# A change to a kernel

A Trainium2 kernel in raw Bass. Each change is traced through the code before it is run; then its result is given, and at the end why.

## The inputs

From the reference program:

~~~python
kernel_name = 'mk_decoder_preln_d4_seqx_r8_54ed21'
~~~

The reference program's inputs, by name, type and shape:

~~~text
x: float32 [4, 256, 256]
ctx_2048: float32 [4, 256, 256]
L0_attn_Wq: float32 [256, 512]
L0_attn_Wk: float32 [256, 256]
L0_attn_Wv: float32 [256, 256]
L0_attn_Wo: float32 [512, 256]
L0_ffn_up_kernel: float32 [256, 1024]
L0_ffn_up_bias: float32 [1024]
L0_ffn_down_kernel: float32 [1024, 256]
L0_ffn_down_bias: float32 [256]
L1_attn_ln1_g: float32 [256]
L1_attn_ln1_b: float32 [256]
L1_attn_ln2_g: float32 [256]
L1_attn_ln2_b: float32 [256]
L1_attn_tm_w: float32 [256]
L1_attn_tm_u: float32 [256]
L1_attn_tm_mu_r: float32 [256]
L1_attn_tm_mu_k: float32 [256]
L1_attn_tm_mu_v: float32 [256]
L1_attn_tm_Wr: float32 [256, 256]
L1_attn_tm_Wk: float32 [256, 256]
L1_attn_tm_Wv: float32 [256, 256]
L1_attn_tm_Wout: float32 [256, 256]
L1_attn_cm_mu_r: float32 [256]
L1_attn_cm_mu_k: float32 [256]
L1_attn_cm_Wr: float32 [256, 256]
L1_attn_cm_Wk: float32 [256, 256]
L1_attn_cm_Wv: float32 [256, 256]
L1_xattn_gamma: float32 []
L1_ffn_down_w: float32 [256, 128]
L1_ffn_down_b: float32 [128]
L1_ffn_up_w: float32 [128, 256]
L1_ffn_up_b: float32 [256]
L1_ffn_router_w: float32 [256, 8]
L1_ffn_router_b: float32 [8]
L1_ffn_shared_w1: float32 [128, 128]
L1_ffn_shared_b1: float32 [128]
L1_ffn_shared_w2: float32 [128, 128]
L1_ffn_shared_b2: float32 [128]
L1_ffn_core_w: float32 [256, 256]
L1_ffn_core_b: float32 [256]
L1_ffn_e0_w1: float32 [128, 128]
L1_ffn_e0_b1: float32 [128]
L1_ffn_e0_w2: float32 [128, 128]
L1_ffn_e0_b2: float32 [128]
L1_ffn_e1_w1: float32 [128, 256]
L1_ffn_e1_b1: float32 [256]
L1_ffn_e1_w2: float32 [256, 128]
L1_ffn_e1_b2: float32 [128]
L1_ffn_e2_w1: float32 [128, 384]
L1_ffn_e2_b1: float32 [384]
L1_ffn_e2_w2: float32 [384, 128]
L1_ffn_e2_b2: float32 [128]
L1_ffn_e3_w1: float32 [128, 512]
L1_ffn_e3_b1: float32 [512]
L1_ffn_e3_w2: float32 [512, 128]
L1_ffn_e3_b2: float32 [128]
L1_ffn_e4_w1: float32 [128, 128]
L1_ffn_e4_b1: float32 [128]
L1_ffn_e4_w2: float32 [128, 128]
L1_ffn_e4_b2: float32 [128]
L1_ffn_e5_w1: float32 [128, 256]
L1_ffn_e5_b1: float32 [256]
L1_ffn_e5_w2: float32 [256, 128]
L1_ffn_e5_b2: float32 [128]
L1_ffn_e6_w1: float32 [128, 384]
L1_ffn_e6_b1: float32 [384]
L1_ffn_e6_w2: float32 [384, 128]
L1_ffn_e6_b2: float32 [128]
L1_ffn_e7_w1: float32 [128, 512]
L1_ffn_e7_b1: float32 [512]
L1_ffn_e7_w2: float32 [512, 128]
L1_ffn_e7_b2: float32 [128]
L2_attn_wq: float32 [256, 256]
L2_attn_wk: float32 [256, 64]
L2_attn_wv: float32 [256, 64]
L2_attn_wo: float32 [256, 256]
L2_ffn_router_w: float32 [16, 256]
L2_ffn_w_gate: float32 [16, 256, 176]
L2_ffn_w_up: float32 [16, 256, 176]
L2_ffn_w_down: float32 [16, 176, 256]
L2_ffn_sh_gate: float32 [256, 704]
L2_ffn_sh_up: float32 [256, 704]
L2_ffn_sh_down: float32 [704, 256]
L2_ffn_sh_gate_w: float32 [256, 1]
L3_attn_wq: float32 [256, 256]
L3_attn_wk: float32 [256, 64]
L3_attn_wv: float32 [256, 64]
L3_attn_wo: float32 [256, 256]
L3_xattn_w: float32 [256]
L3_xattn_u: float32 [256]
L3_ffn_W_up: float32 [1024, 256]
L3_ffn_W_gate: float32 [1024, 256]
L3_ffn_W_down: float32 [256, 1024]
~~~

## The kernel

This version passes the check below. Parts that the changes do not touch are left out, as marked.

~~~python
from contextlib import ExitStack
import numpy as np
import concourse.bass as bass
from concourse import mybir
F32 = mybir.dt.float32
BF16 = mybir.dt.bfloat16
U32 = mybir.dt.uint32
ALU = mybir.AluOpType
ACT = mybir.ActivationFunctionType
AX = mybir.AxisListType.X
P = 128
B, T, D = 4, 256, 256
TT = B * T // P
KD = D // P
CH = 512
NCH = B * T // CH
TPC = CH // P
# ... lines 18 to 31 left out
B_SIZES = {"down": KD * P, "up": D, "router": KD * E1, "sh1": P, "sh2": P, "core": KD * D,
# ... lines 33 to 40 left out
R_SIZES = {"b_dn0": D, "b_up1": D, "b_core": D, "b_router": E1, "gamma": 1}
# ... lines 42 to 96 left out
def build_decoder(nc, x, ctx, wa, wb, wl, w2f, vec, rowv, const, out):
    es = ExitStack()
    def sb(name, shape, dt=F32):
        return es.enter_context(nc.sbuf_tensor(name, shape, dt))
    def sem(name):
        return es.enter_context(nc.semaphore(name))
    X = sb("X", [P, TT, D])
    H = sb("H", [P, TT, D])
    HT = sb("HT", [P, KD, B * T])
    CX = sb("CX", [P, TT, D])
    CXT = sb("CXT", [P, KD, B * T])
# ... lines 108 to 114 left out
    WB = wb_store.enter_context(nc.sbuf_tensor("WB", [P, B_N], F32))
    PS = es.enter_context(nc.psum_tensor("PS", [P, 8, 512], F32))
    gate_rows = nc.dram_tensor("gate_rows", [E2 + 1, B * T], F32, kind="Internal").ap()
    q_parts, k_parts = (nc.dram_tensor(x, [3, D, B * T], BF16, kind="Internal").ap() for x in ("q_parts", "k_parts"))
    xq_parts, xk_parts = (nc.dram_tensor(x, [3, TT * P, D], BF16, kind="Internal").ap() for x in ("xq_parts", "xk_parts"))
# ... lines 120 to 127 left out
    rv = lambda name: part(ROW, R_AT, name)
    cst = lambda name, k=None: part(CST, C_AT, name, k)
    ident = cst("ident")
    def tok(a):
        return a.rearrange("b (h p) d -> p (b h) d", p=P)
    names = ["x_in0", "x_in1", "ctx_in", "const_in", "a_in", "b_in", "late_in", "ctx_turned", "ctx_copied", "masks_made",
             "stats", "moments", "std", "rstd", "normed", "turned", "turned_out",
             "q_staged", "k_staged", "v_staged", "scores", "row_max", "bias", "exps", "turn_a", "turn_b",
             "copied_a", "copied_b", "pv", "den_inv", "heads_out", "head_tmp", "masked",
# ... lines 137 to 143 stand in the diff
    def link(eng, ins, name):
        done[name] += 1
        ins.then_inc(S[name], 1)
        eng.wait_ge(S[name], done[name])
    def load_all():
        with nc.Block() as block:
            @block.sync
            def _(sp):
                half = TT // 2
# ... lines 153 to 163 left out
    def turn_context():
        with nc.Block() as block:
# ... lines 166 to 179 left out
            def _(act):
                for g in range(TT // 2):
                    act.wait_ge(S["ctx_turned"], g + 1)
                    act.activation(CXT[:, :, g * 256:(g + 1) * 256],
                                   PS[:, g, :].rearrange("p (k n) -> p k n", k=KD), ACT.Copy)
    def layernorm(src, dst, dstT=None, gain=None, shift=None, first=False, rows=None, pre=None, split=None):
        with ExitStack() as st:
            tag = str(nc.next_id())
            stats = st.enter_context(nc.sbuf_tensor("stats" + tag, [P, TT, 6], F32))
            mom = st.enter_context(nc.sbuf_tensor("mom" + tag, [P, TT, 2], F32))
            std = st.enter_context(nc.sbuf_tensor("std" + tag, [P, TT], F32))
            rstd = st.enter_context(nc.sbuf_tensor("rstd" + tag, [P, TT], F32))
# ... lines 192 to 194 left out
            with nc.Block() as block:
                @block.vector
                def _(dve):
                    def measure(g):
# ... lines 199 to 204 left out
                        for t in (2 * g, 2 * g + 1):
                            dve.bn_stats(stats[:, t, :], src[:, t, :]).then_inc(S["stats"], 1)
# ... lines 207 to 209 left out
                    def apply(g):
# ... lines 211 to 213 left out
                        for t in (2 * g, 2 * g + 1):
                            dve.tensor_scalar(dst[:, t, :], src[:, t, :], mom[:, t, 0:1], rstd[:, t:t + 1],
                                              ALU.subtract, ALU.mult).then_inc(S["normed"], 1)
# ... lines 217 to 222 left out
                def _(act):
# ... lines 224 to 229 left out
                    def copy(g):
                        act.wait_ge(S["turned"], d["turned"] + g + 1)
                        src_ps = PS[:, tbank(g), :].rearrange("p (k n) -> p k n", k=KD)
                        if gain is None:
                            act.activation(dstT(slice(0, KD), g), src_ps, ACT.Copy)
# ... lines 235 to 238 left out
                    def high(g):
                        act.wait_ge(S["normed"], d["normed"] + 2 * g + 2)
                        act.activation(split[0][:, g, 0], dst[:, 2 * g:2 * g + 2, :], ACT.Copy).then_inc(S["part_h"], 1)
                    def middle(g):
                        act.wait_ge(S["rest"], d["rest"] + g + 1)
                        act.activation(split[0][:, g, 1], split[1][:, g], ACT.Copy).then_inc(S["part_m"], 1)
                    for g in range(NG + 2):
                        if g < NG:
                            root(g)
                        if split is not None and 1 <= g <= NG:
                            high(g - 1)
                        if split is not None and g >= 2:
# ... lines 251 to 253 left out
                if split is not None:
                    @block.gpsimd
                    def _(pool):
                        def low(g):
                            pool.wait_ge(S["part_m"], d["part_m"] + g + 1)
                            pool.tensor_tensor(split[0][:, g, 2], split[1][:, g], split[0][:, g, 1], ALU.subtract
                                               ).then_inc(S["part_l"], 1)
                        for g in range(NG + 1):
                            if g < NG:
                                pool.wait_ge(S["part_h"], d["part_h"] + g + 1)
                                pool.tensor_tensor(split[1][:, g], dst[:, 2 * g:2 * g + 2, :], split[0][:, g, 0], ALU.subtract
                                                   ).then_inc(S["rest"], 1)
# ... lines 266 to 268 left out
                    def _(sp):
                        for g in range(NG):
                            split[2](sp, g, d)
                if dstT is not None or rows is not None:
                    @block.tensor
                    def _(pe):
                        def product(g):
                            lhs, rhs, nk = rows
                            for t in (2 * g, 2 * g + 1):
                                for k in range(nk):
                                    last = pe.matmul(PS[:, t, 0:D], lhs(k, t), rhs(k), start=k == 0, stop=k == nk - 1)
                                last.then_inc(S["o_proj"], 1)
                        def turn(g):
# ... lines 282 to 284 left out
                            for k in range(KD):
                                for j in range(2):
                                    last = pe.transpose(PS[:, tbank(g), k * 256 + j * P:k * 256 + (j + 1) * P],
                                                        dst[:, 2 * g + j, k * P:(k + 1) * P], ident)
# ... lines 289 to 294 left out
            for n, k in (("stats", TT), ("moments", TT), ("std", NG), ("rstd", NG), ("normed", TT),
                         ("turned", NG if dstT is not None else 0), ("o_proj", TT if rows is not None else 0),
                         *((n, NG if split is not None else 0) for n in ("part_h", "rest", "part_m", "part_l"))):
                done[n] += k
    def add_product(dst):
        def pre(dve, g):
            v = dst[:, 2 * g:2 * g + 2, :]
            link(dve, dve.tensor_tensor(v, v, PS[:, 2 * g:2 * g + 2, 0:D], ALU.add), "dve_chain")
# ... lines 303 to 311 left out
    def attention(hd, units, causal, scale, q_of, k_of, v_of, out_of, softcap=None, gamma=None,
# ... lines 313 to 318 left out
        with ExitStack() as st:
            def tmp(name, shape, dt=F32):
                return st.enter_context(nc.sbuf_tensor(name + tag, shape, dt))
# ... lines 322 to 325 left out
            PR = tmp("PR", [P, 2, 2, 512])
            PT = tmp("PT", [P, 2, 2, 512])
# ... lines 328 to 345 left out
            def batches(eng, body):
                body(0, False, True)
                with eng.Fori(1, B - 1) as bb:
                    body(bb, False)
                body(B - 1, True)
            with nc.Block() as block:
# ... lines 352 to 386 left out
                def _(pe):
# ... lines 388 to 428 left out
                    def product(bb, i):
# ... lines 430 to 438 left out
                        for n in range(2):
                            for what in range(2):
                                for h in range(2):
# ... lines 442 to 444 left out
                                    src = PT[:, i % 2, h, T:width] if n else PT[:, i % 2, h, 0:T]
                                    lhs = VM[:, u % 2, n, quad, 32 * s:32 * s + 32] if what == 0 else cols[:, quad, :]
                                    last = pe.matmul(bank[at:at + 32, what * T + lo:what * T + T], lhs, src,
# ... lines 448 to 466 left out
                def _(dve):
# ... lines 468 to 494 left out
                    def normalise(bb, u):
# ... lines 496 to 500 left out
                        dst, add = out_of(bb, u)
                        to = dst if add is None else OU[:, u % 2, :]
                        for lo in (0, P // 2):
                            hi = P // 2 - lo
                            ins = dve.tensor_tensor(to[lo:lo + P // 2], bank[lo:lo + P // 2, 0:T],
                                                    DI[hi:hi + P // 2, u % 2, :], ALU.mult)
                        ins.then_inc(S["heads_out"], 1)
                        if add is not None:
                            dve.wait_ge(S["heads_out"], U + (3 + d["heads_out"]))
                            dve.scalar_tensor_tensor(dst, OU[:, u % 2, :], 1.0 if gamma is None else gamma, dst,
# ... lines 511 to 527 left out
                def _(act):
                    act.nop().then_inc(S["copied_b"], 1)
                    act.nop().then_inc(S["exps"], 2)
                    def exps(bb, i):
# ... lines 532 to 534 left out
                        if softcap is not None:
                            act.wait_ge(S["scores"], G + (1 + 2 * npair + d["scores"]))
                            for m in range(2):
                                n = P * (m + 1) if causal else T
                                v = PR[:, pr, :, m * T:m * T + n]
                                ins = act.activation(v, PS[:, 2 * pr:2 * pr + 2, m * T:m * T + n], ACT.Tanh, scale=scale / softcap)
                                if m == 1:
                                    ins.then_inc(S["exps"], 1)
                            act.wait_ge(S["exps"], G + (3 + d["exps"]))
                            for m in range(2):
                                n = P * (m + 1) if causal else T
                                v = PR[:, pr, :, m * T:m * T + n]
                                ins = act.activation(v, v, ACT.Exp, scale=softcap)
                            ins.then_inc(S["bias"], 1)
                            return
                        act.wait_ge(S["bias"], G + (1 + d["bias"]))
                        for h in range(2):
                            for m in range(2):
                                n = P * (m + 1) if causal else T
                                ins = act.activation(PR[:, pr, h, m * T:m * T + n], PS[:, 2 * pr + h, m * T:m * T + n],
                                                     ACT.Exp, bias=NB[:, pr, 2 * h + m:2 * h + m + 1], scale=scale)
                        ins.then_inc(S["exps"], 1)
                    def copy(bb, i):
# ... lines 558 to 560 left out
                        act.activation(PT[:, i % 2, 1, 0:width], PS[:, 5, 0:width], ACT.Copy).then_inc(S["copied_b"], 1)
# ... lines 562 to 574 left out
                            ("exps", n + 2), ("turn_a", n), ("turn_b", n + 2), ("copied_a", n + 1),
                            ("copied_b", n + 1), ("pv", n + 2 * npair), ("den_inv", B * units),
                            ("heads_out", B * units + 2), ("masked", n if softcap is not None else 0)):
                done[name] += k
    def project(w, nq, hd, QT, KT, V, arrived=None, split=None, first=None):
        d = dict(done)
        cos = cst(f"cos{hd}", 1)
        sin = cst(f"sin{hd}", 1)
        nchunk = CH // T
        work = [(w["q"], w["qp"], QT, j, c) for j in range(nq) for c in range(NCH)]
# ... lines 585 to 598 stand in the diff
                    if arrived is not None:
                        pe.wait_ge(*arrived)
                    for n, (a, ap, _, j, c) in enumerate(work):
                        if n >= 2:
                            pe.wait_ge(S["rope_sin"], d["rope_sin"] + n - 1)
                        for half, wt in enumerate((a, ap)):
                            for k in range(KD):
                                last = pe.matmul(PS[:, 2 * (n % 2) + half, :], wt[:, k, j * P:(j + 1) * P],
                                                 HT[:, k, c * CH:(c + 1) * CH], start=k == 0, stop=k == KD - 1)
                        last.then_inc(S["proj"], 1)
                    for t in range(TT):
                        if t >= 2:
                            pe.wait_ge(S["v_out"], d["v_out"] + t - 1)
                        for k in range(KD):
                            last = pe.matmul(PS[:, 4 + t % 2, 0:D], HT[:, k, t * P:(t + 1) * P], w["v"][:, k, :],
                                             start=k == 0, stop=k == KD - 1)
                        last.then_inc(S["v_proj"], 1)
                @block.vector
                def _(dve):
                    if first is not None:
                        first(dve)
                    for n, (_, _, dst, j, c) in enumerate(work):
                        dve.wait_ge(S["proj"], d["proj"] + n + 1)
                        if split is not None and n >= 2:
                            dve.wait_ge(S["part_l"], d["part_l"] + n - 1)
                        ps = lambda half: PS[:, 2 * (n % 2) + half, :].rearrange("p (b t) -> p b t", t=T)
                        tm = lambda a: a[:, n % 2].rearrange("p (b t) -> p b t", t=T)
                        dve.tensor_tensor(tm(RC), ps(0), cos.to_broadcast([P, nchunk, T]), ALU.mult).then_inc(S["rope_cos"], 1)
                        dve.tensor_tensor(tm(RS), ps(1), sin.to_broadcast([P, nchunk, T]), ALU.mult).then_inc(S["rope_sin"], 1)
                        dve.wait_ge(S["rope_cos"], d["rope_cos"] + n + 1)
                        dve.wait_ge(S["rope_sin"], d["rope_sin"] + n + 1)
                        if split is None:
# ... lines 631 to 666 stand in the diff
        done["v_proj"] += TT
        done["v_out"] += TT
        if split is not None:
            for name in ("rope_sum", "part_h", "rest", "part_m", "part_l"):
                done[name] += len(work)
    def fetch_parts(sp, hd, dst, src, order, name):
        for base in range(2 if hd == 8 else 1):
            for j in range(NSTACK[hd]):
                at = 64 * base + hd * j
                sp.dma_start(dst(base)[at:at + hd], src(order[j], base)).then_inc(S[name], 16)
    def stacked_attention(layer, w, nq, hd, scale, arrived=None):
        QT = HT
        with ExitStack() as s2:
            V = s2.enter_context(nc.sbuf_tensor(f"V{layer}", [P, TT, D], F32))
            r = 32 // hd
            nbase = 2 if hd == 8 else 1
            SQ = s2.enter_context(nc.sbuf_tensor(f"SQ{layer}", [P, D // hd // nbase, B * T], BF16))
            SK = s2.enter_context(nc.sbuf_tensor(f"SK{layer}", [P, nbase, 4, B * T], BF16))
# ... lines 685 to 687 left out
            def fetch(sp, c):
                cs = slice(c * CH, (c + 1) * CH)
                if hd == 8:
                    half = lambda a, which, u: a[which, u * P:(u + 1) * P, cs]
                    q_src = lambda which, u: half(q_parts, which, u).rearrange("(a d) t -> d a t", d=hd)
                    k_src = lambda which, u: half(k_parts, which, u).rearrange("(s r d) t -> d s r t", r=r, d=hd)[:, :, 0]
                else:
                    q_src = lambda which, base: q_parts[which, :, cs].rearrange("(a d) t -> d a t", d=hd)
                    k_src = lambda which, base: k_parts[which, :, cs].rearrange("(a b d) t -> d a b t", a=4, d=hd)[:, :, 0]
                fetch_parts(sp, hd, lambda u: SK[:, u, :, cs], k_src, PARTS_K, f"stacked{c}")
                fetch_parts(sp, hd, lambda u: SQ[:, :, cs], q_src, PARTS_Q, f"stacked{c}")
            NW = nq + 2
            def send(act, SPL, d, n):
# ... lines 701 to 717 stand in the diff
                c = bb * T // CH if isinstance(bb, int) else 1
                return [(f"stacked{c}", at0[f"stacked{c}"] + NR)]
            per = nq // 2
            def queries(b, u, s, quad, lo, n):
                blk = s * r + quad if hd == 8 else (4 * u + s) * r + quad
                return SQ[0:rows, blk, bass.ds(b * T + lo, n)]
            def keys(b, u, s, quad, lo, n):
                a = SK[0:rows, u, s] if hd == 8 else SK[0:rows, 0, 2 * u + s // 2]
                return a[:, bass.ds(b * T + lo, n)]
            attention(hd, nq, True, scale, q_of=None, k_of=None,
                      v_of=lambda b, u, n: V[:, 2 * b + n, (u // per) * P:(u // per + 1) * P],
                      out_of=lambda b, u: (QT[:, u, bass.ds(b * T, T)], None),
                      stack=(queries, keys, arrivals, rest))
            for c in range(NCH):
                done[f"stacked{c}"] += NR
        return ExitStack(), add_product(X), (lambda k, t: QT[:, k, t * P:(t + 1) * P], lambda k: w["o"][:, k, :], nq)
    def self_attention(layer, w, nq, hd, scale, softcap=None, arrived=None):
        st = ExitStack()
        if True:
            QT = st.enter_context(nc.sbuf_tensor(f"QT{layer}", [P, nq, B * T], F32))
            KT = st.enter_context(nc.sbuf_tensor(f"KT{layer}", [P, 2, B * T], F32))
            V = st.enter_context(nc.sbuf_tensor(f"V{layer}", [P, TT, D], F32))
            project(w, nq, hd, QT, KT, V, arrived)
            per = nq // 2
            attention(hd, nq, True, scale,
                      q_of=lambda b, u: QT[:, u, bass.ds(b * T, T)],
                      k_of=lambda b, u: KT[:, u // per, bass.ds(b * T, T)],
                      v_of=lambda b, u, n: V[:, 2 * b + n, (u // per) * P:(u // per + 1) * P],
                      out_of=lambda b, u: (QT[:, u, bass.ds(b * T, T)], None), softcap=softcap)
        return st, add_product(X), (lambda k, t: QT[:, k, t * P:(t + 1) * P], lambda k: w["o"][:, k, :], nq)
    def stacked_cross(hd, SQ, SK, after):
# ... lines 749 to 751 left out
        head = lambda b, u, s, q, lo, n: bass.ds(((2 * b + u) * 8 + s * r + q) * D + lo, n)
# ... lines 753 to 762 left out
    def quantise_fp4():
# ... lines 764 to 766 left out
        with ExitStack() as st:
            def tmp(name, shape, dt=F32):
                return st.enter_context(nc.sbuf_tensor(name + tag, shape, dt))
# ... lines 770 to 774 left out
            with nc.Block() as block:
                @block.scalar
                def _(act):
# ... lines 778 to 782 left out
                    for g in range(8):
                        act.wait_ge(S["turned"], d["turned"] + g + 1)
                        if g < 4:
                            k, f = g // 2, 4 * (g % 2)
                            dst = wA("up0", KD)[:, k, f * P:(f + 4) * P]
                            act.activation(dst, PS[:, g, :], ACT.Copy)
                        else:
                            f = 2 * (g - 4)
                            act.activation(wA("dn0")[:, f * D:(f + 2) * D], PS[:, g, :], ACT.Copy)
                @block.vector
                def _(dve):
                    L = lambda ins: link(dve, ins, "dve_chain")
# ... lines 795 to 814 left out
                def _(pe):
                    upT, dnT = wA("upT0", 8), wA("dnT0", KD)
                    for g in range(8):
                        pe.wait_ge(S["dve_mark"], d["dve_mark"] + 1 + g // 4)
                        for j in range(4):
                            if g < 4:
                                src = upT[:, 4 * (g % 2) + j, (g // 2) * P:(g // 2 + 1) * P]
                            else:
                                f = 2 * (g - 4) + j // 2
                                src = dnT[:, j % 2, f * P:(f + 1) * P]
                            last = pe.transpose(PS[:, g, j * P:(j + 1) * P], src, ident)
# ... lines 826 to 829 left out
    def mlp(n, up, gate, down, mode, bias=None, scales=None, load=None, gates=None, beside=None):
# ... lines 831 to 833 left out
        with ExitStack() as st:
            def tmp(name, shape, dt=F32):
                return st.enter_context(nc.sbuf_tensor(name + tag, shape, dt))
            AO = tmp("AO", [P, NCH, CH])
            MO = tmp("MO", [P, NCH, CH])
            HO = tmp("HO", [P, NCH, CH])
            with nc.Block() as block:
# ... lines 841 to 845 left out
                def _(pe):
                    def go_up(i, c):
                        if gates is not None and c == 0:
                            pe.wait_ge(S[f"w_slot{i % RING2}"], 16 * (i // RING2 + 1))
                        if i >= 1:
                            name = "mult_out" if two else "act_out"
                            pe.wait_ge(S[name], d[name] + NCH * (i - 1) + c + 1)
                        for half, w in enumerate((up, gate) if two else (up,)):
                            for k in range(KD):
                                last = pe.matmul(PS[:, 2 * c + half, :], w(i, k), HT[:, k, c * CH:(c + 1) * CH],
                                                 start=k == 0, stop=k == KD - 1)
                        last.then_inc(S["up_ps"], 1)
                    def go_down(i, c):
                        src, name = (HO, "pool_mark") if gates is not None else (MO, "mult_out") if two else (AO, "act_out")
                        pe.wait_ge(S[name], d[name] + NCH * i + c + 1)
                        for j in range(TPC):
                            t = c * TPC + j
                            last = pe.matmul(PS[:, 4 + t // 2, (t % 2) * D:(t % 2 + 1) * D], src[:, c, j * P:(j + 1) * P],
# ... lines 864 to 866 left out
                    for c in range(NCH):
                        go_up(0, c)
                    for i in range(n):
                        for c in range(NCH):
# ... lines 871 to 874 left out
                def _(act):
                    for i in range(n):
                        for c in range(NCH):
                            act.wait_ge(S["up_ps"], d["up_ps"] + NCH * i + c + 1)
                            if i >= 1:
                                name = "mult_out" if two else "down_ps"
                                act.wait_ge(S[name], d[name] + NCH * (i - 1) + c + 1)
                            if two:
                                ins = act.activation(AO[:, c], PS[:, 2 * c, :], ACT.Silu,
                                                     scale=1.0 if scales is None else scales[:, 0:1])
                            else:
                                ins = act.activation(AO[:, c], PS[:, 2 * c, :], ACT.Gelu_apprx_tanh, bias=bias[:, i:i + 1])
                            ins.then_inc(S["act_out"], 1)
                if two:
                    @block.vector
                    def _(dve):
                        for i in range(n):
                            for c in range(NCH):
                                dve.wait_ge(S["act_out"], d["act_out"] + NCH * i + c + 1)
                                if i >= 1:
                                    name = "pool_mark" if gates is not None else "down_ps"
                                    dve.wait_ge(S[name], d[name] + NCH * (i - 1) + c + 1)
                                if scales is None:
                                    ins = dve.tensor_tensor(MO[:, c], PS[:, 2 * c + 1, :], AO[:, c], ALU.mult)
                                else:
                                    ins = dve.scalar_tensor_tensor(MO[:, c], PS[:, 2 * c + 1, :], scales[:, 1:2],
                                                                   AO[:, c], ALU.mult, ALU.mult)
                                ins.then_inc(S["mult_out"], 1)
# ... lines 903 to 906 left out
                if bias is not None:
                    @block.gpsimd
                    def _(pool):
                        row = rv("b_dn0").rearrange("p (a n) -> p a n", a=1).to_broadcast([P, TT, D])
                        pool.tensor_tensor(X[:], X[:], row, ALU.add).then_inc(S["pool_mark"], 1)
                if gates is not None:
                    @block.gpsimd
                    def _(pool):
                        for i in range(n):
                            for c in range(NCH):
                                pool.wait_ge(S["mult_out"], d["mult_out"] + NCH * i + c + 1)
                                if c == 0:
                                    pool.wait_ge(S[f"g_slot{i % RINGG}"], 32 * (i // RINGG + 1))
                                if i >= 1:
                                    pool.wait_ge(S["down_ps"], d["down_ps"] + NCH * (i - 1) + c + 1)
                                pool.tensor_tensor(HO[:, c], MO[:, c], gates(i)[:, c * CH:(c + 1) * CH],
                                                   ALU.mult).then_inc(S["pool_mark"], 1)
            for name, k in (("up_ps", NCH * n), ("down_ps", NCH * n), ("act_out", NCH * n),
                            ("mult_out", NCH * n if two else 0),
                            ("pool_mark", NCH * n if gates is not None else 1 if bias is not None else 0)):
                done[name] += k
    def mixing():
        tag = str(nc.next_id())
        st = ExitStack()
        def tmp(name, shape, dt=F32):
            return st.enter_context(nc.sbuf_tensor(name + tag, shape, dt))
        N = tmp("N", [P, TT, D])
# ... lines 934 to 942 left out
        halves = [(j, c) for c in range(NCH) for j in range(KD)]
        NHV = len(halves)
        piece = lambda a, j, c: a[:, j, c * CH:(c + 1) * CH]
# ... lines 946 to 951 left out
        def products(pe, d, n, w, bank, wait=None):
            pe.wait_ge(S["dve_mark"], d["dve_mark"] + KD * (n + 1))
            for m, (j, c) in enumerate(halves):
                if wait is not None:
                    pe.wait_ge(S[wait], d[wait] + m + 1)
                for k in range(KD):
                    last = pe.matmul(PS[:, bank + m, :], w[:, k, j * P:(j + 1) * P],
                                     flat(XM[:, n, k])[:, c * CH:(c + 1) * CH], start=k == 0, stop=k == KD - 1)
# ... lines 960 to 967 left out
        with nc.Block() as block:
            @block.vector
            def _(dve):
                link(dve, dve.tensor_tensor(DF[:], cur, prev, ALU.subtract), "dve_chain")
# ... lines 972 to 997 left out
        with nc.Block() as block:
            @block.vector
            def _(dve):
                link(dve, dve.tensor_tensor(DF[:], cur, prev, ALU.subtract), "dve_chain")
# ... lines 1002 to 1007 left out
            def _(pe):
                products(pe, d, 0, wA("ck", KD), 0)
                pe.wait_ge(S["dve_mark"], d["dve_mark"] + 2 * KD)
                for t in range(TT):
                    for k in range(KD):
                        last = pe.matmul(PS[:, 4 + t // 2, (t % 2) * D:(t % 2 + 1) * D], flat(XM[:, 1, k])[:, t * P:(t + 1) * P],
# ... lines 1014 to 1034 left out
    def route(E, extra, weights, logits_of, gates_of, G, GT):
# ... lines 1036 to 1038 left out
        with ExitStack() as st:
            def tmp(name, shape, dt=F32):
                return st.enter_context(nc.sbuf_tensor(name + tag, shape, dt))
# ... lines 1042 to 1045 left out
            with nc.Block() as block:
# ... lines 1047 to 1068 left out
                def _(dve):
# ... lines 1070 to 1074 left out
                    dve.tensor_tensor(PRB[:], LG[:], wide(r1), ALU.subtract).then_inc(S["dve_mark"], 1)
# ... lines 1076 to 1096 left out
    def experts1():
# ... lines 1098 to 1100 left out
        with ExitStack() as st:
            def tmp(name, shape, dt=F32):
                return st.enter_context(nc.sbuf_tensor(name + tag, shape, dt))
# ... lines 1104 to 1110 left out
            HA = tmp("HA", [P, 4, CH])
            HB = tmp("HB", [P, 4, CH])
# ... lines 1113 to 1118 left out
            def gates_of(dve, L, PRB, RK, LG, r1, r2, wide, d):
                L(dve.tensor_reduce(r2[:], PRB[:], AX, ALU.max))
                dve.tensor_tensor(LG[:], PRB[:], wide(r2), ALU.subtract).then_inc(S["dve_mark"], 1)
# ... lines 1122 to 1129 left out
            work = [(f, c) for f in range(n_all) for c in range(NCH)]
            with nc.Block() as block:
# ... lines 1132 to 1138 left out
                def _(pe):
# ... lines 1140 to 1144 left out
                    def go_up(n):
# ... lines 1146 to 1149 left out
                        pe.matmul(PS[:, n % 2, :], w, GH[:, c * CH:(c + 1) * CH], start=True, stop=True).then_inc(S["up_ps"], 1)
# ... lines 1151 to 1201 left out
                def _(dve):
# ... lines 1203 to 1205 left out
                    for n, (f, c) in enumerate(work):
# ... lines 1207 to 1209 left out
                        if f < NF:
                            ins = dve.scalar_tensor_tensor(HB[:, n % 4, :], HA[:, n % 4, :], gb1[:, f:f + 1],
                                                           GB[:, owner[f], c * CH:(c + 1) * CH], ALU.subtract, ALU.mult)
                        else:
                            ins = dve.tensor_scalar(HB[:, n % 4, :], HA[:, n % 4, :], 0.1, None, ALU.mult)
                        ins.then_inc(S["mult_out"], 1)
# ... lines 1216 to 1219 left out
                    dve.wait_ge(S["down_ps"], d["down_ps"] + len(work))
# ... lines 1221 to 1223 left out
                    for t in range(TT):
                        dve.wait_ge(S["o_proj"], d["o_proj"] + t + 1)
                        dve.tensor_tensor(X[:, t, :], X[:, t, :], PS[:, t % 4, 0:D], ALU.add).then_inc(S["x_added"], 1)
# ... lines 1227 to 1230 left out
    def experts2():
        tag = str(nc.next_id())
        with ExitStack() as st:
            def tmp(name, shape, dt=F32):
                return st.enter_context(nc.sbuf_tensor(name + tag, shape, dt))
# ... lines 1236 to 1249 left out
            def load(sp, d):
                sp.dma_start(gate_rows[:, :], GT[0:E2 + 1, :]).then_inc(S["gates_sent"], 16)
                def weights(i):
                    if i >= RING2:
                        sp.wait_ge(S["down_ps"], d["down_ps"] + NCH * (i - RING2 + 1))
                    sp.dma_start(W2[:, i % RING2, :], w2f[i]).then_inc(S[f"w_slot{i % RING2}"], 16)
                def gates(i):
                    if i >= RINGG:
                        sp.wait_ge(S["pool_mark"], d["pool_mark"] + NCH * (i - RINGG + 1))
# ... lines 1259 to 1273 left out
    def wkv_scan():
# ... lines 1275 to 1277 left out
        with ExitStack() as st:
            def tmp(name, shape, dt=F32):
                return st.enter_context(nc.sbuf_tensor(name + tag, shape, dt))
            O, PN, QN = (tmp(x, [P, NS, T + 1]) for x in ("O", "PN", "QN"))
            A2, E2_, EV, A1 = (tmp(x, [P, NS, T]) for x in ("A2", "E2", "EV", "A1"))
            K = HT[:].rearrange("p k (b t) -> p (k b) t", t=T)
            V = CXT[:].rearrange("p k (b t) -> p (k b) t", t=T)
# ... lines 1285 to 1287 left out
            with nc.Block() as block:
                @block.vector
                def _(dve):
# ... lines 1291 to 1294 left out
                    for s in range(NS):
                        k = s // B
                        ins = dve.tensor_tensor_scan(O[:, s, 1:T + 1], w[:, k:k + 1].to_broadcast([P, T]), K[:, s, :], -1e38,
                                                     ALU.add, ALU.max)
                    L(ins)
                    dve.tensor_tensor(E2_[:], K, new(O), ALU.subtract).then_inc(S["dve_mark"], 1)
                    for k in range(KD):
                        ins = dve.scalar_tensor_tensor(half(A2, k), half(old(O), k), w[:, k:k + 1], half(new(O), k),
                                                       ALU.add, ALU.subtract)
                    ins.then_inc(S["dve_mark"], 1)
# ... lines 1305 to 1307 left out
                    for s in range(NS):
                        dve.tensor_tensor_scan(PN[:, s, 1:T + 1], A2[:, s, :], EV[:, s, :], 0.0, ALU.mult, ALU.add)
                        ins = dve.tensor_tensor_scan(QN[:, s, 1:T + 1], A2[:, s, :], E2_[:, s, :], 0.0, ALU.mult, ALU.add)
                    L(ins)
                    for k in range(KD):
                        ins = dve.scalar_tensor_tensor(half(EV, k), half(K, k), u[:, k:k + 1], half(old(O), k), ALU.add, ALU.max)
                    L(ins)
                    dve.tensor_tensor(A1[:], old(O), EV[:], ALU.subtract).then_inc(S["dve_mark"], 1)
                    for k in range(KD):
                        ins = dve.scalar_tensor_tensor(half(E2_, k), half(K, k), u[:, k:k + 1], half(EV, k), ALU.add, ALU.subtract)
                    ins.then_inc(S["dve_mark"], 1)
# ... lines 1319 to 1348 left out
    def ternary(SC):
        d = dict(done)
        tag = str(nc.next_id())
        with ExitStack() as st:
            def tmp(name, shape, dt=F32):
                return st.enter_context(nc.sbuf_tensor(name + tag, shape, dt))
# ... lines 1355 to 1392 left out
    def cross16(left):
        hd = 16
        NR = 16 * NSTACK[hd]
        with ExitStack() as cs:
# ... lines 1397 to 1403 left out
            with ExitStack() as ss:
                SPL = ss.enter_context(nc.sbuf_tensor("SPLX", [P, TT // 2, 3, 2, D], BF16))
                REST = CX[:].rearrange("p (g t) d -> p g t d", t=2)
                def send(sp, g, d):
                    fetch(sp, g, SK, xk_parts, PARTS_K)
                    sp.wait_ge(S["part_l"], d["part_l"] + g + 1)
                    for t in range(2):
                        sp.dma_start(xq_parts[:, (2 * g + t) * P:(2 * g + t + 1) * P, :].rearrange("a p c -> p a c"),
                                     SPL[:, g, :, t]).then_inc(S["parts_out"], 16)
                    if g == TT // 2 - 1:
                        sp.wait_ge(S["parts_out"], d["parts_out"] + 16 * TT)
# ... lines 1415 to 1419 left out
            def rest(sp):
# ... lines 1421 to 1428 left out
    def context_parts():
        st = ExitStack()
        SPL = st.enter_context(nc.sbuf_tensor("SPLC", [P, 3, TT, D], BF16))
        REST = st.enter_context(nc.sbuf_tensor("RESTC", [P, TT, D], F32))
        def vector(dve):
# ... lines 1434 to 1437 left out
            dve.tensor_tensor(SPL[:, 2], REST[:], SPL[:, 1], ALU.subtract).then_inc(S["part_l"], 1)
        def sync(sp, d):
            sp.wait_ge(S["part_l"], d["part_l"] + 1)
            for k in range(3):
                sp.dma_start(xk_parts[k].rearrange("(t p) c -> p t c", p=P), SPL[:, k]).then_inc(S["parts_out"], 16)
            sp.wait_ge(S["parts_out"], d["parts_out"] + 48)
# ... lines 1444 to 1460 left out
        st, vector, sync = context_parts()
# ... lines 1462 to 1569 left out
~~~

## The check

Each version is built for the chip and then run in the instruction-level simulator with its race detector on. The run must end, and the outputs must be finite and agree with the reference within bounds. A version can fail by a data race, a semaphore race, a deadlock, NaN or inf, wrong values, a read of memory that it has not written, or a refusal by the build. The simulator fills memory that was never written with NaN and refuses most reads of bytes that still belong to an earlier tile.

## Change 1, to the kernel above

~~~diff
--- before.py
+++ after.py
@@ -137,7 +137,7 @@
              "proj", "proj_rot", "rot_free", "rope_cos", "rope_sin", "rope_sum", "v_proj", "v_out", "o_proj", "x_added",
              "up_ps", "act_out", "down_ps", "gate_ps", "mult_out", "dve_chain", "pool_chain", "act_chain", "pe_mark",
              "dve_mark", "act_mark", "pool_mark", "bias_in", "gates", "gates_sent", "gates_back",
-             "part_h", "rest", "part_m", "part_l", "parts_out", "stacked0", "stacked1", "stacked2", "stacked3",
+             "part_h", "rest", "part_m", "part_l", "parts_out", "chunk_out0", "chunk_out1", "stacked0", "stacked1", "stacked2", "stacked3",
              "out_done"] + [f"w_slot{j}" for j in range(RING2)] + [f"g_slot{j}" for j in range(RINGG)]
     S = {n: sem(n) for n in names}
     done = dict.fromkeys(names, 0)
@@ -585,14 +585,19 @@
         work += [(w["k"], w["kp"], KT, j, c) for j in range(2) for c in range(NCH)]
         if split is not None:
             work = [(a, ap, to, j, c) for c in range(NCH) for (a, ap, to, j, c2) in work if c2 == c]
-        NW = len(work) // NCH
         with ExitStack() as st:
             tag = str(nc.next_id())
             if split is not None:
-                SPL = st.enter_context(nc.sbuf_tensor("SPL" + tag, [P, NW, 3, CH], BF16))
+                SPL = st.enter_context(nc.sbuf_tensor("SPL" + tag, [P, len(work), 3, CH], BF16))
             RC = st.enter_context(nc.sbuf_tensor("RC" + tag, [P, 2, CH], F32))
             RS = st.enter_context(nc.sbuf_tensor("RS" + tag, [P, 2, CH], F32))
             ROT, REST = RC, RS
+            def values_out(eng):
+                for t in range(TT):
+                    eng.wait_ge(S["v_proj"], d["v_proj"] + t + 1)
+                    dst, src = V[:, t, :], PS[:, 4 + t % 2, 0:D]
+                    ins = eng.tensor_copy(dst, src) if split is not None else eng.activation(dst, src, ACT.Copy)
+                    ins.then_inc(S["v_out"], 1)
             with nc.Block() as block:
                 @block.tensor
                 def _(pe):
@@ -631,36 +636,39 @@
                             dve.tensor_tensor(dst[:, j, c * CH:(c + 1) * CH], RC[:, n % 2], RS[:, n % 2], ALU.add)
                         else:
                             dve.tensor_tensor(ROT[:, n % 2], RC[:, n % 2], RS[:, n % 2], ALU.add).then_inc(S["rope_sum"], 1)
+                    if split is not None:
+                        values_out(dve)
                 if split is not None:
                     @block.gpsimd
                     def _(pool):
-                        for n in range(len(work)):
-                            spl = SPL[:, n % NW]
-                            pool.wait_ge(S["rope_sum"], d["rope_sum"] + n + 1)
-                            pool.wait_ge(S["part_h"], d["part_h"] + n + 1)
-                            pool.tensor_tensor(REST[:, n % 2], ROT[:, n % 2], spl[:, 0], ALU.subtract).then_inc(S["rest"], 1)
-                            pool.wait_ge(S["part_m"], d["part_m"] + n + 1)
-                            pool.tensor_tensor(spl[:, 2], REST[:, n % 2], spl[:, 1], ALU.subtract).then_inc(S["part_l"], 1)
+                        for n in range(len(work) + 1):
+                            if n < len(work):
+                                pool.wait_ge(S["rope_sum"], d["rope_sum"] + n + 1)
+                                pool.wait_ge(S["part_h"], d["part_h"] + n + 1)
+                                pool.tensor_tensor(REST[:, n % 2], ROT[:, n % 2], SPL[:, n, 0], ALU.subtract
+                                                   ).then_inc(S["rest"], 1)
+                            if n:
+                                m = n - 1
+                                pool.wait_ge(S["part_m"], d["part_m"] + m + 1)
+                                pool.tensor_tensor(SPL[:, m, 2], REST[:, m % 2], SPL[:, m, 1], ALU.subtract
+                                                   ).then_inc(S["part_l"], 1)
                     @block.sync
                     def _(sp):
                         split[1](sp, d)
                 @block.scalar
                 def _(act):
-                    for n in range(len(work) if split is not None else 0):
-                        spl = SPL[:, n % NW]
-                        if n:
-                            split[0](act, SPL, d, n - 1)
-                        if n >= NW:
-                            act.wait_ge(S["parts_out"], d["parts_out"] + 16 * NW)
-                        act.wait_ge(S["rope_sum"], d["rope_sum"] + n + 1)
-                        act.activation(spl[:, 0], ROT[:, n % 2], ACT.Copy).then_inc(S["part_h"], 1)
-                        act.wait_ge(S["rest"], d["rest"] + n + 1)
-                        act.activation(spl[:, 1], REST[:, n % 2], ACT.Copy).then_inc(S["part_m"], 1)
-                    if split is not None:
-                        split[0](act, SPL, d, len(work) - 1)
-                    for t in range(TT):
-                        act.wait_ge(S["v_proj"], d["v_proj"] + t + 1)
-                        act.activation(V[:, t, :], PS[:, 4 + t % 2, 0:D], ACT.Copy).then_inc(S["v_out"], 1)
+                    if split is None:
+                        values_out(act)
+                        return
+                    for n in range(len(work) + 2):
+                        if n < len(work):
+                            act.wait_ge(S["rope_sum"], d["rope_sum"] + n + 1)
+                            act.activation(SPL[:, n, 0], ROT[:, n % 2], ACT.Copy).then_inc(S["part_h"], 1)
+                        if 1 <= n <= len(work):
+                            act.wait_ge(S["rest"], d["rest"] + n)
+                            act.activation(SPL[:, n - 1, 1], REST[:, (n - 1) % 2], ACT.Copy).then_inc(S["part_m"], 1)
+                        if n >= 2:
+                            split[0](act, SPL, d, n - 2)
         done["proj"] += len(work)
         done["rope_cos"] += len(work)
         done["rope_sin"] += len(work)
@@ -701,17 +709,18 @@
                 c, j = n // NW, n % NW
                 dst, j2 = (q_parts, j) if j < nq else (k_parts, j - nq)
                 act.wait_ge(S["part_l"], d["part_l"] + n + 1)
-                act.dma_start(dst[:, j2 * P:(j2 + 1) * P, c * CH:(c + 1) * CH].rearrange("a p t -> p a t"), SPL[:, j]
-                              ).then_inc(S["parts_out"], 16)
+                act.dma_start(dst[:, j2 * P:(j2 + 1) * P, c * CH:(c + 1) * CH].rearrange("a p t -> p a t"), SPL[:, n]
+                              ).then_inc(S[f"chunk_out{c}"], 16)
             def split(sp, d):
-                sp.wait_ge(S["parts_out"], d["parts_out"] + 16 * NW)
+                sp.wait_ge(S["chunk_out0"], d["chunk_out0"] + 16 * NW)
                 fetch(sp, 0)
-                sp.wait_ge(S["parts_out"], d["parts_out"] + 16 * NW * NCH)
+                sp.wait_ge(S["chunk_out1"], d["chunk_out1"] + 16 * NW)
             def zeros(dve):
                 dve.memset(SK[64:128, 0], 0.0)
                 dve.memset(SK[0:64, 1], 0.0)
             project(w, nq, hd, None, None, V, arrived, (send, split), zeros if hd == 8 else None)
-            done["parts_out"] += 16 * NCH * (nq + 2)
+            for c in range(NCH):
+                done[f"chunk_out{c}"] += 16 * NW
             def rest(sp):
                 fetch(sp, 1)
             def arrivals(bb):
~~~

### Trace

1. The hunks, in order.
 - Names: adds semaphores `chunk_out0` and `chunk_out1`.
 - `project` head: drops the local `NW`; `SPL` grows from `[P, NW, 3, CH]` to `[P, len(work), 3, CH]`; adds `values_out(eng)`, which reads PS banks 4 and 5, writes `V`, and uses `v_proj`/`v_out`.
 - DVE: calls `values_out(dve)` after the rope loop when `split` is set.
 - Pool: pipelined, rest(n) and then low(n-1), indexing `SPL[:, n]`.
 - ACT: pipelined, high(n), middle(n-1), send(n-2); the `parts_out` slot wait is removed; V copies stay on ACT only without `split`.
 - `send`/`split` in `stacked_attention`: source `SPL[:, n]`, completion on `chunk_out{c}`, and the matching `done` bookkeeping.

2. Names and scopes. `S` and `done` are both built from `names`, and `d = dict(done)` in `project` is taken later, so `d["chunk_out0"]` exists. `c` is `n // NW` with NCH = 1024/512 = 2, so only 0 and 1 occur. `send` and `split` use the `NW = nq + 2` of `stacked_attention`, which is still defined. In `project` every use of the removed `NW` has gone with the hunks. The list gains two semaphores; it holds roughly eighty names plus the rings, against 256 in the Trainium skill's overview.

3. Does `SPL[:, n]` match the data sent? With D = 256, nq = 2 is the natural size, giving NW = 4 and len(work) = 8. `work` is reordered by c, so n = 0..3 are chunk 0 (q0, q1, k0, k1) and n = 4..7 are chunk 1. `send` has c = n // 4, j = n % 4, the same order. At n = 5: c = 1, j = 1, `q_parts` rows 128..255, columns 512..1023, source `SPL[:, 5]`, which is where q1 of chunk 1 was written. Source shape `[P, 3, 512]` equals the rearranged destination. The mapping is right.

4. The removed wait `act.wait_ge(S["parts_out"], ... 16 * NW)` guarded reuse of an SPL slot by n >= NW. Each of the 8 items now owns its slot, so no write follows a DMA read within the block. The remaining hazard is release of SPL at the end of `project`. `split` waits `chunk_out0 + 16*NW` and then `chunk_out1 + 16*NW`; four DMAs of 16 each give 64 per semaphore. Both full counts arrive before SP leaves the block, so all eight DMA reads are over when the space is reused.

5. Could `fetch(sp, 0)` start early? On one shared semaphore, a chunk 1 DMA's increments could help fill a count of 64, as the Trainium skill's DMA page warns for DMAs in flight that share one semaphore. Here `chunk_out0` receives only the four chunk 0 DMAs, and 64 is their full total, so that mixture cannot occur. `fetch(sp, 1)` runs in `rest`, in the later attention block, after `chunk_out1` was waited on. The base for the next stacked layer is `done[f"chunk_out{c}"] += 16 * NW`, equal to what was added. `parts_out` receives no increments here and `done["parts_out"]` is no longer raised, so its other users stay consistent.

6. Pipeline progress, base 0.
 - n = 0: DVE raises rope_sum to 1; ACT high(0) makes part_h 1; Pool rest(0) makes rest 1.
 - n = 1: DVE has no part_l wait; ACT high(1), then waits rest >= 1 for middle(0), part_m 1. Pool waits rope_sum 2 and part_h 2 for rest(1), then part_m 1 for low(0), part_l 1.
 - n = 2: DVE waits part_l >= 1, met by low(0), which Pool issues in its trip 1, before rest(2). ACT high(2), middle(1), then send(0) waits part_l >= 1: met.
 - n = 5: DVE waits part_l >= 4, low(3), from Pool trip 4, which needs middle(3) from ACT trip 4. ACT reaches that before high(5). Send(2) in ACT trip 4 needs low(2), from Pool trip 3. No cycle.
 - Tail: Pool trip 8 does low(7) after middle(7) of ACT trip 8; ACT trip 8 also does send(6), and trip 9 does send(7), waiting part_l 8. The loops `+ 1` and `+ 2` cover every item exactly once.

7. Do the two ROT/REST slots survive the overlap, given `ROT, REST = RC, RS`? Pool rest(n) overwrites RS[n%2] after rope_sum n+1, so DVE has read RS. DVE item n+2 rewrites RC and RS of that slot after part_l >= n+1, so low(n) is done. low(n) was preceded by Pool's wait on part_m n+1 (ACT's read of REST over) and by part_h n+1 (ACT's read of ROT over). Rest(n+1) in between uses the other slot. This closes for n = 0 and 3 alike; for n = 7 no item n+2 follows.

8. Does low(m) read REST on Pool after a Pool write with no wait? The Pool instructions are not a barrier by themselves. However, ACT middle(m) waits rest >= m+1, its completion raises part_m, and Pool waits part_m m+1. The write is ordered through ACT. The same chain covers the DMA: part_l n+1 follows part_m and part_h, so all three pieces of `SPL[:, n]` have landed before ACT issues `dma_start`.

9. V copies on DVE. PE fills bank 4 at t = 0 and bank 5 at t = 1 with no wait, then at t = 2 waits v_out >= 1, the copy of t = 0; at t = 7 it waits v_out >= 6, covering t = 5, the last user of bank 5. DVE reaches these after its eighth item, and PE's projections precede its V matmuls and depend only on rope_sin. No wait circles back. DVE reads a bank only after v_proj t+1 while PE writes the other one, so no bank is shared. A PSUM read with an fp32 SBUF write is legal for VectorE, and Copy semantics are unchanged. V is read in the attention block afterwards.

10. Without `split`, ACT runs `values_out(act)` and returns: the same eight copies, counts and banks. `zeros` writes SK[64:128, 0] and SK[0:64, 1] while fetch(0) writes SK[0:64, 0] and SK[64:128, 1]; these are disjoint.

11. Space. SPL goes from 12288 to 24576 bytes per partition for NW = 4, only during `project`; with RC and RS the stage holds 32 KiB. Attention later holds PR and PT (16 KiB) and further temporaries in the same span. WB, weights and constants are sized in left-out lines, so the total cannot be formed; nothing printed shows an overflow.

12. The riskiest new access is the reuse of the two REST/ROT slots with a one-item lag, closed by DVE's `wait_ge(S["part_l"], d["part_l"] + n - 1)`. The second is the SPL release, closed by the `chunk_out1` wait. The only residue is the unsummed 12 KiB. The forecast is a pass.

Verdict before the run: it passes the check (chance of passing: 90 in 100).

### Result

The version passed the check.

## Why change 1 passed

A near version failed with a semaphore race:

~~~text
SemaphoreRace: Activation (I-5825) waits for semaphore $163 parts_out >= 64, which can be met by Activation (I-5817) (incremented it to 64) and also by Activation (I-5823) (incremented it to 80): on hardware the wait may pass after either.
~~~

From that version to this one:

~~~diff
--- before.py
+++ after.py
@@ -138,5 +138,5 @@
              "up_ps", "act_out", "down_ps", "gate_ps", "mult_out", "dve_chain", "pool_chain", "act_chain", "pe_mark",
              "dve_mark", "act_mark", "pool_mark", "bias_in", "gates", "gates_sent", "gates_back",
-             "part_h", "rest", "part_m", "part_l", "parts_out", "stacked0", "stacked1", "stacked2", "stacked3",
+             "part_h", "rest", "part_m", "part_l", "parts_out", "chunk_out0", "chunk_out1", "stacked0", "stacked1", "stacked2", "stacked3",
              "out_done"] + [f"w_slot{j}" for j in range(RING2)] + [f"g_slot{j}" for j in range(RINGG)]
     S = {n: sem(n) for n in names}
@@ -586,9 +586,8 @@
         if split is not None:
             work = [(a, ap, to, j, c) for c in range(NCH) for (a, ap, to, j, c2) in work if c2 == c]
-        NW = len(work) // NCH
         with ExitStack() as st:
             tag = str(nc.next_id())
             if split is not None:
-                SPL = st.enter_context(nc.sbuf_tensor("SPL" + tag, [P, NW, 3, CH], BF16))
+                SPL = st.enter_context(nc.sbuf_tensor("SPL" + tag, [P, len(work), 3, CH], BF16))
             RC = st.enter_context(nc.sbuf_tensor("RC" + tag, [P, 2, CH], F32))
             RS = st.enter_context(nc.sbuf_tensor("RS" + tag, [P, 2, CH], F32))
@@ -647,10 +646,10 @@
                                 pool.wait_ge(S["rope_sum"], d["rope_sum"] + n + 1)
                                 pool.wait_ge(S["part_h"], d["part_h"] + n + 1)
-                                pool.tensor_tensor(REST[:, n % 2], ROT[:, n % 2], SPL[:, n % NW, 0], ALU.subtract
+                                pool.tensor_tensor(REST[:, n % 2], ROT[:, n % 2], SPL[:, n, 0], ALU.subtract
                                                    ).then_inc(S["rest"], 1)
                             if n:
                                 m = n - 1
                                 pool.wait_ge(S["part_m"], d["part_m"] + m + 1)
-                                pool.tensor_tensor(SPL[:, m % NW, 2], REST[:, m % 2], SPL[:, m % NW, 1], ALU.subtract
+                                pool.tensor_tensor(SPL[:, m, 2], REST[:, m % 2], SPL[:, m, 1], ALU.subtract
                                                    ).then_inc(S["part_l"], 1)
                     @block.sync
@@ -664,11 +663,9 @@
                     for n in range(len(work) + 2):
                         if n < len(work):
-                            if n >= NW:
-                                act.wait_ge(S["parts_out"], d["parts_out"] + 16 * (n - NW + 1))
                             act.wait_ge(S["rope_sum"], d["rope_sum"] + n + 1)
-                            act.activation(SPL[:, n % NW, 0], ROT[:, n % 2], ACT.Copy).then_inc(S["part_h"], 1)
+                            act.activation(SPL[:, n, 0], ROT[:, n % 2], ACT.Copy).then_inc(S["part_h"], 1)
                         if 1 <= n <= len(work):
                             act.wait_ge(S["rest"], d["rest"] + n)
-                            act.activation(SPL[:, (n - 1) % NW, 1], REST[:, (n - 1) % 2], ACT.Copy).then_inc(S["part_m"], 1)
+                            act.activation(SPL[:, n - 1, 1], REST[:, (n - 1) % 2], ACT.Copy).then_inc(S["part_m"], 1)
                         if n >= 2:
                             split[0](act, SPL, d, n - 2)
@@ -713,15 +710,16 @@
                 dst, j2 = (q_parts, j) if j < nq else (k_parts, j - nq)
                 act.wait_ge(S["part_l"], d["part_l"] + n + 1)
-                act.dma_start(dst[:, j2 * P:(j2 + 1) * P, c * CH:(c + 1) * CH].rearrange("a p t -> p a t"), SPL[:, j]
-                              ).then_inc(S["parts_out"], 16)
+                act.dma_start(dst[:, j2 * P:(j2 + 1) * P, c * CH:(c + 1) * CH].rearrange("a p t -> p a t"), SPL[:, n]
+                              ).then_inc(S[f"chunk_out{c}"], 16)
             def split(sp, d):
-                sp.wait_ge(S["parts_out"], d["parts_out"] + 16 * NW)
+                sp.wait_ge(S["chunk_out0"], d["chunk_out0"] + 16 * NW)
                 fetch(sp, 0)
-                sp.wait_ge(S["parts_out"], d["parts_out"] + 16 * NW * NCH)
+                sp.wait_ge(S["chunk_out1"], d["chunk_out1"] + 16 * NW)
             def zeros(dve):
                 dve.memset(SK[64:128, 0], 0.0)
                 dve.memset(SK[0:64, 1], 0.0)
             project(w, nq, hd, None, None, V, arrived, (send, split), zeros if hd == 8 else None)
-            done["parts_out"] += 16 * NCH * (nq + 2)
+            for c in range(NCH):
+                done[f"chunk_out{c}"] += 16 * NW
             def rest(sp):
                 fetch(sp, 1)
~~~

The easiest break is SPL reuse under the pipelined schedule. ACT now runs two items ahead of `split[0](act, SPL, d, n - 2)`, and several sends can be in flight when a later item needs space.

The near version kept NW slots and waited `d["parts_out"] + 16 * (n - NW + 1)` on one semaphore. With NW = 4, sends 0 and 1 are issued before the wait of n = 4. The increments of either can count towards that wait, so meeting it does not show that slot 0 is free. The message says this: `parts_out >= 64` can be met by I-5817 (to 64) or I-5823 (to 80). Likely these are sends 0 and 1 over a base of 48, left by `context_parts`; the message names neither, and the call order is left out.

This version writes `SPL[:, n]` in a buffer of `len(work)` items, so no wait for SPL reuse exists. SP waits only for each chunk's total, `16 * NW` on `chunk_out0`, then on `chunk_out1`. All NW sends of a chunk must land to meet it, and a chunk 1 send cannot count towards chunk 0. The second wait also holds SPL until its last DMA read.

The rule against a partial count shared by DMAs in flight comes from the message and from the Trainium skill's DMA page.

The trace in hindsight. The forecast was right. Steps 4 and 5 decided it: one slot per item, and full totals on a semaphore per chunk. Step 2 is false in "roughly eighty names plus the rings": the printed list has 71 with the two new ones. Step 9 is false in "depend only on rope_sin": `pe.wait_ge(*arrived)` also stands before the projections when `arrived` is given. Step 3 took nq = 2 as "the natural size" without giving the reason: `q_parts` has D = 256 rows and `fetch` reads them all, 128 per item. The `16 * NW` argument holds for any nq. Step 10's disjointness rests on NSTACK, which is left out. The pass settles the open space doubt of steps 11 and 12, and the orderings as far as the race detector sees them; no chip run is shown.

To carry over. When pipelining lets more sends be in flight, check that every wait on their shared semaphore asks for the total of all DMAs that any engine can have issued on it by then, apart from those ordered after the increments that the wait counts; otherwise look for separate slots and semaphores per group, as here.
